# A change to a kernel

A Trainium2 kernel in raw Bass for eight cores. Each change is traced through the code before it is run; then its result is given, and at the end why.

## The inputs

From the reference program:

~~~python
kernel_name = 'mk_sandwich_d1_jaxref_2048_734a41'
def setup_inputs(seed: int = 0):
    np.random.seed(seed)
    _w = jnp.asarray
    def _L0_attn_setup():
        import jax, jax.numpy as jnp
        import numpy as np
        B, S, D, H = (2, 2048, 2048, 16)
        HD = D // H
        key = jax.random.key(seed)
        ks = jax.random.split(key, 5)
        scale = 0.02
        return {'hidden_states': jax.random.normal(ks[0], (B, S, D), dtype=jnp.float32), 'Wqkv_w': jax.random.normal(ks[1], (3 * D, D), dtype=jnp.float32) * scale, 'Wqkv_b': jax.random.normal(ks[2], (3 * D,), dtype=jnp.float32) * scale, 'out_w': jax.random.normal(ks[3], (D, D), dtype=jnp.float32) * scale, 'out_b': jax.random.normal(ks[4], (D,), dtype=jnp.float32) * scale}
    _L0_attn_in = _L0_attn_setup()
    def _L0_ffn_setup():
        import jax, jax.numpy as jnp
        import numpy as np
        LHS_BITS = 8
        RHS_BITS = 8
        def fake_quant(x, bits, axes):
            qmax = 2.0 ** (bits - 1) - 1.0
            amax = jnp.max(jnp.abs(x), axis=axes, keepdims=True)
            scale = jnp.where(amax > 0, amax / qmax, jnp.ones_like(amax))
            q = jnp.clip(jnp.round(x / scale), -qmax, qmax) * scale
            return x + jax.lax.stop_gradient(q - x)
        key = jax.random.key(seed)
        k1, k2, k3 = jax.random.split(key, 3)
        B, S, D, F = (4, 2048, 2048, 2048)
        x = jax.random.normal(k1, (B, S, D), dtype=jnp.float32)
        kernel = jax.random.normal(k2, (D, F), dtype=jnp.float32) * (1.0 / np.sqrt(D))
        bias = jax.random.normal(k3, (F,), dtype=jnp.float32) * 0.02
        return {'x': x, 'kernel': kernel, 'bias': bias}
    _L0_ffn_in = _L0_ffn_setup()
    _d = {
        "L0_attn_hidden_states": _L0_attn_in["hidden_states"],
        "L0_attn_Wqkv_w": _L0_attn_in["Wqkv_w"],
        "L0_attn_Wqkv_b": _L0_attn_in["Wqkv_b"],
        "L0_attn_out_w": _L0_attn_in["out_w"],
        "L0_attn_out_b": _L0_attn_in["out_b"],
        "L0_ffn_kernel": _L0_ffn_in["kernel"],
        "L0_ffn_bias": _L0_ffn_in["bias"],
    }
    _x0 = _d["L0_attn_hidden_states"]
    _d["L0_attn_hidden_states"] = jax.random.normal(jax.random.fold_in(jax.random.key(seed), 1), (4, 4096, 2048), dtype=_x0.dtype)
    del _x0
    return _d
~~~

## The kernel

This version passes the check below. Parts that the changes do not touch are left out, as marked.

~~~python
import numpy as np
from contextlib import ExitStack
import concourse.bass as bass
import concourse.mybir as mybir
from concourse.bass_utils import run_bass_kernel_spmd
F32 = mybir.dt.float32
BF16 = mybir.dt.bfloat16
I32 = mybir.dt.int32
AF = mybir.ActivationFunctionType
OP = mybir.AluOpType
AX = mybir.AxisListType.X
B, S, D, H, HD = 4, 4096, 2048, 16, 128
TA, TO = 4096, 2048
DC = 16
SMS = 0.08838834764831845
NCORE = 8
def v_group(t, vg):
    if vg >= 2:
        return 256 + 32 * (vg - 2) + t
    if t >= 16:
        return 224 + 16 * vg + t - 16
    return 4 * vg + t if t < 4 else 2 * t + vg
def v_count(n):
    return n if n < 32 else n - 192
Q0, K0 = 32, 96
G_CHUNKS = [3, 3, 3, 3, 2, 3, 3, 3, 3, 3, 3]
G_FIRST = [sum(G_CHUNKS[:g]) for g in range(11)]
NG = 11
DEN_G = 4
NT = 64
HEADROOM = 60.0
ROUND = 12582912.0
def build_program():
    nc = bass.Bass("TRN2", target_bir_lowering=False)
    x_in = nc.dram_tensor("x", [TA, D], F32, kind="ExternalInput").ap()
    wqk = nc.dram_tensor("wqk", [128, 32 * 2048], F32, kind="ExternalInput").ap()
    wv_d = nc.dram_tensor("wv", [128, 4 * 8192], F32, kind="ExternalInput").ap()
    wo_d = nc.dram_tensor("wo", [128, 16 * 2048], F32, kind="ExternalInput").ap()
    kern_d = nc.dram_tensor("kern", [128, 16 * 2048], F32, kind="ExternalInput").ap()
    kernT_d = nc.dram_tensor("kernT", [128, 16 * 2048], F32, kind="ExternalInput").ap()
    bqkv_d = nc.dram_tensor("bqkv", [128, 48], F32, kind="ExternalInput").ap()
    bvrow_d = nc.dram_tensor("bvrow", [1, 2048], F32, kind="ExternalInput").ap()
    obrow_d = nc.dram_tensor("obrow", [1, 2048], F32, kind="ExternalInput").ap()
    fbrow_d = nc.dram_tensor("fbrow", [1, 2048], F32, kind="ExternalInput").ap()
    out_d = nc.dram_tensor("out", [TO, D], F32, kind="ExternalOutput").ap()
    khh = nc.dram_tensor("khh", [H, 128, TA], BF16, kind="Internal").ap()
    vhh = nc.dram_tensor("vhh", [32, 128, 2048], BF16, kind="Internal").ap()
    qhh = nc.dram_tensor("qhh", [H, 128, TO], BF16, kind="Internal").ap()
    ctxh = nc.dram_tensor("ctxh", [H, 128, TO], BF16, kind="Internal").ap()
    sksh = nc.dram_tensor("sksh", [2048], F32, kind="Internal").ap()
    skrh = nc.dram_tensor("skrh", [2048], F32, kind="Internal").ap()
    nqh = nc.dram_tensor("nqh", [H, TO], BF16, kind="Internal").ap()
    mkh = nc.dram_tensor("mkh", [4, 32], F32, kind="Internal").ap()
    nch = nc.dram_tensor("nch", [H, TO], BF16, kind="Internal").ap()
    bqh = nc.dram_tensor("bqh", [1, 2048], BF16, kind="Internal").ap()
    ctx = ExitStack()
    E = ctx.enter_context
    def sem(name):
        return E(nc.semaphore(name))
    def pair(name):
        return [sem(name + "0"), sem(name + "1")]
    stage_end = sem("stage_end")
    bias_ld, fb_ld = sem("bias_ld"), sem("fb_ld")
    kt_ld, kt_max = pair("kt_ld"), sem("kt_max")
    skale_ok, skale_st = sem("skale_ok"), sem("skale_st")
    const_ok, fbias_ok, fbias_st = sem("const_ok"), sem("fbias_ok"), sem("fbias_st")
    x_ld = pair("x_ld")
    ln1_v, ln1_s, ident_ok = sem("ln1_v"), sem("ln1_s"), sem("ident_ok")
    h1t_mm, h1t_ev = sem("h1t_mm"), sem("h1t_ev")
    w_ld = pair("w_ld")
    wv0_ld = [sem("wv0_ld%d" % i) for i in range(4)]
    wv_ld = [None, sem("wv1_ld"), sem("wv2_ld"), sem("wv3_ld")]
    bv_ld = sem("bv_ld")
    proj_mm, proj_ev = sem("proj_mm"), sem("proj_ev")
    qk_st = [sem("qk_st%d" % i) for i in range(4)]
    v_st = pair("v_st")
    sq_ok, nrm_mm, nrm_ev = sem("sq_ok"), sem("nrm_mm"), sem("nrm_ev")
    nq_st, kmax_ok, mk_st, bnd_ld = pair("nq_st"), sem("kmax_ok"), sem("mk_st"), sem("bnd_ld")
    bnd_v, bnd_s, shift_ok, shift_st = sem("bnd_v"), sem("bnd_s"), sem("shift_ok"), sem("shift_st")
    sk_ld = sem("sk_ld")
    k_ld, v_ld, q_ld = pair("k_ld"), pair("v_ld"), pair("q_ld")
    kern_ld, kern_q = sem("kern_ld"), sem("kern_q")
    s_mm, p_exp, pv_mm, ctx_ev = sem("s_mm"), sem("p_exp"), sem("pv_mm"), sem("ctx_ev")
    acc_ok, den_ok, den_mm, den_ev = sem("acc_ok"), sem("den_ok"), sem("den_mm"), sem("den_ev")
    ctx_st = [sem("ctx_st%d" % i) for i in range(4)]
    wo_ld = [sem("wo_ld%d" % i) for i in range(4)]
    ob_ld, bq_ld, ct_ld = sem("ob_ld"), sem("bq_ld"), pair("ct_ld")
    xr_ld = [sem("xr_ld%d" % i) for i in range(4)]
    out_mm, ffn_mm, xqt_mm, xqt_ev = sem("out_mm"), sem("ffn_mm"), sem("xqt_mm"), sem("xqt_ev")
    var_ok, rstd_ok, nm_ok, t_ok = sem("var_ok"), sem("rstd_ok"), sem("nm_ok"), sem("t_ok")
    m3_ok, c_ok, inv_ok, cs_ok, q_ok = sem("m3_ok"), sem("c_ok"), sem("inv_ok"), sem("cs_ok"), sem("q_ok")
    z_ev, zs_ok, zr_ok, ab_ok, u_ok = sem("z_ev"), sem("zs_ok"), sem("zr_ok"), sem("ab_ok"), sem("u_ok")
    out_ok, out_st = sem("out_ok"), pair("out_st")
    ones_f = E(nc.sbuf_tensor("ones_f", [1, 128], F32))
    ones_rbf = E(nc.sbuf_tensor("ones_rbf", [1, 128], BF16))
    epsv = E(nc.sbuf_tensor("epsv", [128, 1], F32))
    bqkv = E(nc.sbuf_tensor("bqkv_sb", [128, 48], F32))
    smal = E(nc.sbuf_tensor("smal", [128, 16], F32))
    sm1 = E(nc.sbuf_tensor("sm1", [1, 16], F32))
    skT = E(nc.sbuf_tensor("skT", [128, 16], F32))
    skpT = E(nc.sbuf_tensor("skpT", [128, 16], F32))
    skrT = E(nc.sbuf_tensor("skrT", [128, 16], F32))
    onesm = E(nc.sbuf_tensor("onesm", [128, 128], BF16))
    ident = E(nc.sbuf_tensor("ident", [128, 128], BF16))
    st1 = ExitStack()
    A1 = st1.enter_context
    h1fm = A1(nc.sbuf_tensor("h1fm", [128, 16 * 4096], BF16))
    wvb = [A1(nc.sbuf_tensor("wvb0", [128, 8192], BF16)), A1(nc.sbuf_tensor("wvb1", [128, 8192], BF16))]
    wfc = [A1(nc.sbuf_tensor("wfc0", [128, 2048], BF16)), A1(nc.sbuf_tensor("wfc1", [128, 2048], BF16))]
    bvB = A1(nc.sbuf_tensor("bvB", [128, 2048], BF16))
    qk = [A1(nc.sbuf_tensor("qk%d" % i, [128, 512], BF16)) for i in range(4)]
    sq = [A1(nc.sbuf_tensor("sq%d" % i, [128, 512], BF16)) for i in range(4)]
    vst = [A1(nc.sbuf_tensor("vst0", [128, 512], BF16)), A1(nc.sbuf_tensor("vst1", [128, 512], BF16))]
    nqrow = [A1(nc.sbuf_tensor("nqrow0", [128, 512], BF16)), A1(nc.sbuf_tensor("nqrow1", [128, 512], BF16))]
    nk2 = A1(nc.sbuf_tensor("nk2", [128, 32], F32))
    bn1 = A1(nc.sbuf_tensor("bn1", [128, 24], F32))
    mv1 = [A1(nc.sbuf_tensor("mv10", [128, 2], F32)), A1(nc.sbuf_tensor("mv11", [128, 2], F32))]
    nm1 = [A1(nc.sbuf_tensor("nm10", [128, 1], F32)), A1(nc.sbuf_tensor("nm11", [128, 1], F32))]
    rs1 = [A1(nc.sbuf_tensor("rs10", [128, 2], F32)), A1(nc.sbuf_tensor("rs11", [128, 2], F32))]
    st1x = ExitStack()
    xst = [st1x.enter_context(nc.sbuf_tensor("xst0", [128, 2048], F32)),
           st1x.enter_context(nc.sbuf_tensor("xst1", [128, 2048], F32))]
    h1t = st1x.enter_context(nc.sbuf_tensor("h1t", [128, 2048], BF16))
    st1x.close()
    ktst = [A1(nc.sbuf_tensor("ktst0", [128, 2048], F32)), A1(nc.sbuf_tensor("ktst1", [128, 2048], F32))]
    fb_row, bq_row = ktst[0][0:1, :], ktst[1][0:1, 0:1024].bitcast(BF16)
    kmax = A1(nc.sbuf_tensor("kmax", [128, 9], F32))
    bndq = A1(nc.sbuf_tensor("bndq", [128, 256], BF16))
    bnd = A1(nc.sbuf_tensor("bnd", [128, 256], F32))
    shift = A1(nc.sbuf_tensor("shift", [128, 256], BF16))
    st1.close()
    ps3 = ExitStack()
    psS = [ps3.enter_context(nc.psum_tensor("psS0", [128, 1536], F32)),
           ps3.enter_context(nc.psum_tensor("psS1", [128, 1536], F32))]
    psO = [ps3.enter_context(nc.psum_tensor("psO0", [128, 512], F32)),
           ps3.enter_context(nc.psum_tensor("psO1", [128, 512], F32))]
    ps3.close()
    ps1 = ExitStack()
    psT = ps1.enter_context(nc.psum_tensor("psT", [128, 2048], BF16))
    psN = [ps1.enter_context(nc.psum_tensor("psN0", [128, 512], F32)),
           ps1.enter_context(nc.psum_tensor("psN1", [128, 512], F32))]
    ps1.close()
    psY = E(nc.psum_tensor("psY", [128, 2048], F32))
    ps4 = ExitStack()
    psQ = ps4.enter_context(nc.psum_tensor("psQ", [128, 2048], BF16))
    ps4.close()
    psF = E(nc.psum_tensor("psF", [128, 2048], F32))
    psB = [psF[:, k * 512:(k + 1) * 512] for k in range(4)]
    st3a = ExitStack()
    kq = st3a.enter_context(nc.sbuf_tensor("kq", [128, 16 * 2048], BF16))
    wob3 = st3a.enter_context(nc.sbuf_tensor("wob3", [128, 8192], BF16))
    ctxt0 = st3a.enter_context(nc.sbuf_tensor("ctxt0", [128, 2048], BF16))
    st3 = ExitStack()
    A3 = st3.enter_context
    Kh = [A3(nc.sbuf_tensor("Kh0", [128, 4096], BF16))]
    Vh = [A3(nc.sbuf_tensor("Vh0", [128, 4096], BF16))]
    Qh = [A3(nc.sbuf_tensor("Qh0", [128, 2048], BF16))]
    negc = [A3(nc.sbuf_tensor("negc0", [128, 2048], BF16))]
    SKb = A3(nc.sbuf_tensor("SKb", [128, 2048], F32))
    RSKb = A3(nc.sbuf_tensor("RSKb", [128, 2048], F32))
    kst = A3(nc.sbuf_tensor("kst0", [128, 2048], F32))
    Kh.append(A3(nc.sbuf_tensor("Kh1", [128, 4096], BF16)))
    Vh.append(A3(nc.sbuf_tensor("Vh1", [128, 4096], BF16)))
    Qh.append(A3(nc.sbuf_tensor("Qh1", [128, 2048], BF16)))
    negc.append(A3(nc.sbuf_tensor("negc1", [128, 2048], BF16)))
    P = [A3(nc.sbuf_tensor("P%d" % i, [128, 3072 if i < 5 else 1536], BF16)) for i in range(6)]
    acc = A3(nc.sbuf_tensor("acc", [128, 3072], BF16))
    acc2 = A3(nc.sbuf_tensor("acc2", [128, 1536], BF16))
    acc3 = A3(nc.sbuf_tensor("acc3", [128, 512], BF16))
    accb = A3(nc.sbuf_tensor("accb", [128, 512], BF16))
    ctxst = [A3(nc.sbuf_tensor("ctxst0", [128, 512], BF16)), A3(nc.sbuf_tensor("ctxst1", [128, 512], BF16))]
    rden = A3(nc.sbuf_tensor("rden", [128, 512], F32))
    st3.close()
    st4 = ExitStack()
    A4 = st4.enter_context
    wob = [A4(nc.sbuf_tensor("wob%d" % i, [128, 8192], BF16)) for i in range(3)] + [wob3]
    ctxt = [ctxt0, A4(nc.sbuf_tensor("ctxt1", [128, 2048], BF16))]
    xt = [A4(nc.sbuf_tensor("xt%d" % i, [128, 2048], BF16)) for i in range(4)]
    xc = A4(nc.sbuf_tensor("xc", [128, 2048], F32))
    xq = A4(nc.sbuf_tensor("xq", [128, 2048], BF16))
    xqT = A4(nc.sbuf_tensor("xqT", [128, 2048], BF16))
    zt = [A4(nc.sbuf_tensor("zt0", [128, 2048], F32)), A4(nc.sbuf_tensor("zt1", [128, 2048], F32))]
    zq = A4(nc.sbuf_tensor("zq", [128, 2048], BF16))
    bqB = A4(nc.sbuf_tensor("bqB", [128, 2048], BF16))
    obr = A4(nc.sbuf_tensor("obr", [128, 512], BF16))
    bnO = A4(nc.sbuf_tensor("bnO", [128, 24], F32))
    bnX = A4(nc.sbuf_tensor("bnX", [128, 24], F32))
    bnZ = A4(nc.sbuf_tensor("bnZ", [128, 24], F32))
    mvO = A4(nc.sbuf_tensor("mvO", [128, 2], F32))
    mvX = A4(nc.sbuf_tensor("mvX", [128, 2], F32))
    mvZ = A4(nc.sbuf_tensor("mvZ", [128, 2], F32))
    var2 = A4(nc.sbuf_tensor("var2", [128, 2], F32))
    rstd2 = A4(nc.sbuf_tensor("rstd2", [128, 2], F32))
    nm = A4(nc.sbuf_tensor("nm", [128, 1], F32))
    m3 = A4(nc.sbuf_tensor("m3", [128, 1], F32))
    r3 = A4(nc.sbuf_tensor("r3", [128, 2], F32))
    amax = A4(nc.sbuf_tensor("amax", [128, 2], F32))
    sx = [A4(nc.sbuf_tensor("sx0", [128, 1], F32)), A4(nc.sbuf_tensor("sx1", [128, 1], F32))]
    zmax = A4(nc.sbuf_tensor("zmax", [128, 8], F32))
    za = A4(nc.sbuf_tensor("za", [128, 1], F32))
    zb = A4(nc.sbuf_tensor("zb", [128, 1], F32))
    st4.close()
    st3a.close()
    def sync_program(e):
        def load_ctx(i):
            e.dma_start(ctxt[i % 2][:].rearrange("p (h t) -> p h t", h=H),
                        ctxh[:, :, i * 128:(i + 1) * 128].transpose([1, 0, 2])).then_inc(ct_ld[i % 2], 16)
        def store_out(j):
            e.wait_ge(out_ok, j + 1)
            e.dma_start(out_d[j * 128:(j + 1) * 128, :], zt[j % 2][:]).then_inc(out_st[j % 2], 16)
        def load_x(i):
            if i >= 2:
                e.wait_ge(ln1_s, i - 1)
            e.dma_start(xst[i % 2][:], x_in[i * 128:(i + 1) * 128, :]).then_inc(x_ld[i % 2], 16)
        def store_v(t, vg):
            m = v_count(v_group(t, vg))
            e.wait_ge(proj_ev, v_group(t, vg) + 1)
            e.dma_start(vhh[t][:, vg * 512:(vg + 1) * 512], vst[m % 2][:]).then_inc(v_st[m % 2], 16)
        def store_norms(head):
            e.wait_ge(nrm_ev, head + 1)
            e.dma_start(nqh[head:head + 1, :].rearrange("o (r f) -> (o r) f", r=4),
                        nqrow[head % 2][0:128:32, :]).then_inc(nq_st[head % 2], 16)
# ... lines 223 to 267 left out
        e.dma_start(sksh.rearrange("(c p) -> p c", p=128), skpT[:],
                    allow_slow_non_contiguous=True).then_inc(skale_st, 16)
        e.dma_start(skrh.rearrange("(c p) -> p c", p=128), skrT[:],
                    allow_slow_non_contiguous=True).then_inc(skale_st, 16)
        e.wait_ge(kmax_ok, 1)
        e.dma_start(mkh[:], nk2[0:128:32, :]).then_inc(mk_st, 16)
# ... lines 274 to 277 left out
        for head in range(H):
            e.dma_start(kmax[head * 8:(head + 1) * 8, 0:8].rearrange("p (r c) -> p r c", r=4),
                        mkh[:, 2 * head:2 * head + 2].partition_broadcast(8),
                        allow_slow_non_contiguous=True).then_inc(bnd_ld, 16)
        for t in range(16, 32):
            store_v(t, 0)
        e.wait_ge(fbias_ok, 1)
        e.dma_start(bqh[:], bq_row).then_inc(fbias_st, 16)
        e.wait_ge(shift_ok, 1)
        e.dma_start(nch.rearrange("h (b f) -> (h b) f", b=8), shift[:]).then_inc(shift_st, 16)
        for t in range(16, 32):
            store_v(t, 1)
# ... lines 290 to 301 left out
        def load_head(h):
            p = h % 2
            if h >= 2:
                e.wait_ge(pv_mm, 4 * NG * (h - 1))
            e.dma_start(Kh[p][:], khh[h][:, :]).then_inc(k_ld[p], 16)
            e.dma_start(Vh[p][:], vhh[:, :, h * 128:(h + 1) * 128].transpose([1, 0, 2])).then_inc(v_ld[p], 16)
            e.dma_start(Qh[p][:], qhh[h][:, :]).then_inc(q_ld[p], 16)
            e.dma_start(negc[p][0:96:32, :], nch[h:h + 1, :].broadcast_to([3, TO])).then_inc(q_ld[p], 16)
        load_head(0)
        e.dma_start(SKb[:], sksh.rearrange("(o f) -> o f", o=1).broadcast_to([128, 2048])).then_inc(sk_ld, 16)
        e.dma_start(RSKb[:], skrh.rearrange("(o f) -> o f", o=1).broadcast_to([128, 2048])).then_inc(sk_ld, 16)
        for t in range(NT):
            h, qt = t // 4, t % 4
            if t % 3 == 0 and t < 48:
                if t >= 3:
                    e.wait_ge(kern_q, t // 3)
                e.dma_start(kst[:], kern_d[:, t // 3 * 2048:(t // 3 + 1) * 2048]).then_inc(kern_ld, 16)
            if qt == 0 and h + 1 < H:
                load_head(h + 1)
            e.wait_ge(ctx_ev, t + 1)
            e.dma_start(ctxh[h, :, qt * 512:(qt + 1) * 512], ctxst[t % 2][:]).then_inc(ctx_st[qt], 16)
            if t == 60:
                e.wait_ge(ctx_st[0], 256)
                load_ctx(0)
        e.wait_ge(stage_end, 8)
        e.dma_start(bqB[:], bqh.broadcast_to([128, 2048])).then_inc(bq_ld, 16)
        for i in range(1, 16):
            if i % 4 == 0:
                e.wait_ge(ctx_st[i // 4], 256)
            if i >= 2:
                e.wait_ge(out_mm, 4 * (i - 1))
            load_ctx(i)
            if i >= 4:
                store_out(i - 4)
# ... lines 336 to 339 left out
    def gpsimd_program(e):
# ... lines 341 to 344 left out
        for k in range(4):
            e.dma_start(wvb[0][:, k * 2048:(k + 1) * 2048], wv_d[:, k * 2048:(k + 1) * 2048]).then_inc(wv0_ld[k], 16)
        e.dma_start(bvB[:], bvrow_d[:].broadcast_to([128, 2048])).then_inc(bv_ld, 16)
        e.wait_ge(x_ld[1], 32)
        e.dma_start(wvb[1][:], wv_d[:, 8192:16384]).then_inc(wv_ld[1], 16)
        e.wait_ge(x_ld[0], 16 * 7)
        for fc in range(32):
            if fc >= 2:
                e.wait_ge(proj_mm, Q0 + 4 * (fc - 1) if fc <= 17 else K0 + 8 * (fc - 17))
            e.dma_start(wfc[fc % 2][:], wqk[:, fc * 2048:(fc + 1) * 2048]).then_inc(w_ld[fc % 2], 16)
        e.wait_ge(proj_mm, v_group(31, 0) + 1)
# ... lines 356 to 361 left out
        def load_wo(fg):
            e.dma_start(wob[fg][:].rearrange("p (dc f) -> p dc f", dc=16),
                        wo_v[:, :, fg * 512:(fg + 1) * 512]).then_inc(wo_ld[fg], 16)
        load_wo(3)
        e.wait_ge(pv_mm, 4 * NG * 15)
        e.wait_ge(kern_q, 16)
        load_wo(0)
# ... lines 369 to 376 left out
    def tensor_program(e):
        def turn(i):
            e.wait_ge(ln1_s, i + 1)
            if i >= 1:
                e.wait_ge(h1t_ev, i)
            for dc in range(DC):
                tr = e.transpose(psT[:, dc * 128:(dc + 1) * 128], h1t[:, dc * 128:(dc + 1) * 128], ident[:])
            tr.then_inc(h1t_mm, 1)
        def project_v(t, vg):
            n = v_group(t, vg)
            e.wait_ge(h1t_ev, t + 1)
            if n >= 4:
                e.wait_ge(proj_ev, n - 3)
            for dc in range(DC):
                if n == 0 and dc % 4 == 0:
                    e.wait_ge(wv0_ld[dc // 4], 16)
                mm = e.matmul(psB[n % 4], h1fm[:, dc * 4096 + t * 128:dc * 4096 + (t + 1) * 128],
                              wvb[vg % 2][:, dc * 512:(dc + 1) * 512], start=(dc == 0), stop=(dc == DC - 1))
            mm.then_inc(proj_mm, 1)
        def project_qk(n, fc, tt):
            e.wait_ge(proj_ev, n - 3)
            for dc in range(DC):
                mm = e.matmul(psB[n % 4], wfc[fc % 2][:, dc * 128:(dc + 1) * 128],
                              h1fm[:, dc * 4096 + tt * 512:dc * 4096 + (tt + 1) * 512],
                              start=(dc == 0), stop=(dc == DC - 1))
            mm.then_inc(proj_mm, 1)
        def norms(u):
            e.wait_ge(sq_ok, u + 1)
            if u >= 2:
                e.wait_ge(nrm_ev, u - 1)
            for k in range(4):
                mm = e.matmul(psN[u % 2][32 * k:32 * k + 32, :], onesm[:, 0:32], sq[k][:],
                              start=True, stop=True, tile_position=(0, 32 * k), skip_group_check=True)
            mm.then_inc(nrm_mm, 1)
        e.wait_ge(ident_ok, 1)
        turn(0)
# ... lines 413 to 433 left out
        for fc in range(16):
            e.wait_ge(w_ld[fc % 2], 16 * (8 + fc // 2 + 1))
            if fc == 0:
                e.wait_ge(h1t_ev, 32)
            for half in range(2):
                for tt in range(4 * half, 4 * half + 4):
                    project_qk(K0 + 8 * fc + tt, fc, tt)
                norms(15 + 2 * fc + half)
        for t in range(16, 32):
            project_v(t, 0)
# ... lines 444 to 453 left out
        def values(n):
            t, g = n // NG, n % NG
            h = t // 4
            if g == 0:
                if t >= 2:
                    e.wait_ge(ctx_ev, t - 1)
                if t % 4 == 0:
                    e.wait_ge(v_ld[h % 2], 16 * (h // 2 + 1))
            for j in range(G_CHUNKS[g]):
                kc = G_FIRST[g] + j
                col = j * 512 + (G_CHUNKS[g - 1] * 512 if g % 2 else 0)
                mm = e.matmul(psO[t % 2][:], Vh[h % 2][:, kc * 128:(kc + 1) * 128], P[g // 2][:, col:col + 512],
                              start=(kc == 0), stop=(kc == 31), skip_group_check=True)
            mm.then_inc(pv_mm, 1)
        n = 0
        for t in range(NT):
            h, qt = t // 4, t % 4
            p = h % 2
            if qt == 0:
                e.wait_ge(k_ld[p], 16 * (h // 2 + 1))
                e.wait_ge(q_ld[p], 32 * (h // 2 + 1))
            for g in range(NG):
                if n >= 2:
                    e.wait_ge(p_exp, n - 1)
                if t >= 1 and g == DEN_G:
                    e.wait_ge(den_ok, t)
                    e.matmul(psS[n % 2][:, 1024:1536], onesm[:], accb[:], start=True, stop=True).then_inc(den_mm, 1)
                if t >= 1 and g == DEN_G + 2:
                    e.wait_ge(den_ev, t)
                for j in range(G_CHUNKS[g]):
                    r = 32 * j
                    e.matmul(psS[n % 2][:, j * 512:(j + 1) * 512], onesm[r:r + 1, :],
                             negc[p][r:r + 1, qt * 512:(qt + 1) * 512], start=True, stop=False)
                for j in range(G_CHUNKS[g]):
                    kc = G_FIRST[g] + j
                    mm = e.matmul(psS[n % 2][:, j * 512:(j + 1) * 512], Kh[p][:, kc * 128:(kc + 1) * 128],
                                  Qh[p][:, qt * 512:(qt + 1) * 512], start=False, stop=True)
                mm.then_inc(s_mm, 1)
                if n >= 2:
                    values(n - 2)
                n += 1
        e.wait_ge(p_exp, n)
        values(n - 2)
        values(n - 1)
        e.wait_ge(den_ok, NT)
        e.matmul(psS[0][:, 1024:1536], onesm[:], accb[:], start=True, stop=True).then_inc(den_mm, 1)
        e.drain().then_inc(stage_end, 1)
        e.wait_ge(stage_end, 8)
        e.wait_ge(ob_ld, 16)
        for i in range(18):
            if i < 16:
# ... lines 505 to 507 left out
                for fg in range(4):
                    r = 32 * fg
                    e.matmul(psY[:, fg * 512:(fg + 1) * 512], onesm[r:r + 1, :], obr[r:r + 1, :],
                             start=True, stop=False, tile_position=(r, 0))
                for fg in range(4):
                    e.wait_ge(wo_ld[fg], 16)
                    for dc in range(DC):
                        mm = e.matmul(psY[:, fg * 512:(fg + 1) * 512], ctxt[i % 2][:, dc * 128:(dc + 1) * 128],
                                      wob[fg][:, dc * 512:(dc + 1) * 512], start=False, stop=(dc == DC - 1))
                    mm.then_inc(out_mm, 1)
            if i >= 2:
                j = i - 2
                e.wait_ge(xqt_ev, 2 * (j + 1))
                for fg in range(4):
                    if j >= 1:
                        e.wait_ge(z_ev, 4 * (j - 1) + fg + 1)
                    for dc in range(DC):
                        mm = e.matmul(psF[:, fg * 512:(fg + 1) * 512], xqT[:, dc * 128:(dc + 1) * 128],
                                      kq[:, dc * 2048 + fg * 512:dc * 2048 + (fg + 1) * 512],
                                      start=(dc == 0), stop=(dc == DC - 1))
                    mm.then_inc(ffn_mm, 1)
            if 1 <= i <= 16:
                e.wait_ge(q_ok, i)
# ... lines 531 to 536 left out
    def vector_program(v):
# ... lines 538 to 540 left out
        v.memset(smal[:], 0.0)
        v.memset(onesm[:], 1.0)
        v.memset(sm1[:], 0.0).then_inc(const_ok, 1)
        def layer_norm(i):
            v.wait_ge(x_ld[i % 2], 16 * (i // 2 + 1))
            if i >= 2:
                v.wait_ge(ln1_s, i - 1)
            for c in range(4):
                v.bn_stats(bn1[:, c * 6:(c + 1) * 6], xst[i % 2][:, c * 512:(c + 1) * 512])
            v.drain()
            v.bn_aggr(mv1[i % 2][:], bn1[:])
            v.drain()
            v.tensor_scalar_mul(nm1[i % 2][:], mv1[i % 2][:, 0:1], -1.0).then_inc(ln1_v, 1)
            v.drain()
        def evict_v(t, vg):
            n = v_group(t, vg)
            m = v_count(n)
            if m >= 2:
                v.wait_ge(v_st[m % 2], 16 * (m // 2))
            v.wait_ge(proj_mm, n + 1)
            v.tensor_add(vst[m % 2][:], psB[n % 4], bvB[:, vg * 512:(vg + 1) * 512]).then_inc(proj_ev, 1)
        def evict_qk(n, fc):
            if n >= Q0 + 4:
                v.wait_ge(qk_st[n % 4], 16 * ((n - Q0) // 4))
            v.wait_ge(proj_mm, n + 1)
            if n % 4 == 0:
                v.drain()
            v.tensor_scalar(qk[n % 4][:], psB[n % 4], bqkv[:, fc:fc + 1], None, OP.add).then_inc(proj_ev, 1)
        def squares(u):
            if u >= 1:
                v.wait_ge(nrm_mm, u)
            v.drain()
            for k in range(4):
                sqr = v.tensor_mul(sq[k][:], qk[k][:], qk[k][:])
            sqr.then_inc(sq_ok, 1)
        def keep_norms(u):
            v.wait_ge(nrm_mm, u + 1)
            if u < 16:
                if u >= 2:
                    v.wait_ge(nq_st[u % 2], 16 * (u // 2))
                v.tensor_copy(nqrow[u % 2][:], psN[u % 2][:]).then_inc(nrm_ev, 1)
            else:
                v.reduce_max(nk2[:, u - 16:u - 15], psN[u % 2][:], axis=AX).then_inc(nrm_ev, 1)
        layer_norm(0)
# ... lines 585 to 610 left out
        for fc in range(16):
            for half in range(2):
                u = 16 + 2 * fc + half
                for tt in range(4 * half, 4 * half + 4):
                    evict_qk(K0 + 8 * fc + tt, 16 + fc)
                squares(u)
                keep_norms(u - 1)
            v.wait_ge(kt_ld[fc % 2], 16 * (fc // 2 + 1))
            v.reduce_max(skT[:, fc:fc + 1], ktst[fc % 2][:], axis=AX,
                         apply_absolute_value=True).then_inc(kt_max, 1)
        v.drain()
        v.tensor_scalar_max(skT[:], skT[:], 1e-30)
        v.drain()
        v.reciprocal(skrT[:], skT[:])
        v.drain()
        v.tensor_scalar_mul(skrT[:], skrT[:], 127.0)
# ... lines 627 to 631 left out
        v.wait_ge(fb_ld, 16)
        v.reduce_max(sm1[0:1, 0:1], fb_row, axis=AX, apply_absolute_value=True)
        v.drain()
        v.tensor_scalar(sm1[0:1, 1:2], sm1[0:1, 0:1], 1.0 / 127.0, 1e-30, OP.mult, OP.max)
        v.drain()
        v.reciprocal(sm1[0:1, 2:3], sm1[0:1, 1:2])
        v.drain()
        v.tensor_scalar(fb_row, fb_row, sm1[0:1, 2:3], None, OP.mult)
# ... lines 640 to 644 left out
        for t in range(19, 32):
            evict_v(t, 0)
            if t == 24:
                v.wait_ge(bnd_ld, 16 * 17)
                v.reduce_max(kmax[:, 8:9], kmax[:, 0:8], axis=AX)
                v.drain()
                v.tensor_scalar(bnd[:], bndq[:], kmax[:, 8:9], 1e-12, OP.mult, OP.max).then_inc(bnd_v, 1)
            if t == 28:
                v.wait_ge(bnd_s, 1)
# ... lines 654 to 661 left out
        v.wait_ge(sk_ld, 32)
        def quant_kernel(h, step):
            if step == 0:
                v.wait_ge(kern_ld, 16 * (h + 1))
                v.tensor_mul(kst[:], kst[:], RSKb[:])
                v.drain()
            elif step == 1:
                v.tensor_scalar(kst[:], kst[:], ROUND, ROUND, OP.add, OP.subtract)
                v.drain()
            elif step == 2:
                v.tensor_mul(kq[:, h * 2048:(h + 1) * 2048], kst[:], SKb[:]).then_inc(kern_q, 1)
        def normalise_context(t, slot):
            h, qt = t // 4, t % 4
            v.wait_ge(den_mm, t + 1)
            v.drain()
            v.tensor_copy(rden[:], psS[slot][:, 1024:1536]).then_inc(den_ev, 1)
            v.drain()
            v.reciprocal(rden[:], rden[:])
            v.wait_ge(pv_mm, NG * (t + 1))
            if t >= 2:
                v.wait_ge(ctx_st[(t - 2) % 4], 16 * ((t - 2) // 4 + 1))
            v.drain()
            v.tensor_mul(ctxst[t % 2][:], psO[t % 2][:], rden[:]).then_inc(ctx_ev, 1)
        for t in range(NT):
            n = t * NG
            if t >= 1:
                normalise_context(t - 1, (n + DEN_G) % 2)
            v.wait_ge(p_exp, n + 4)
            v.tensor_add(acc[:], P[0][:], P[1][:]).then_inc(acc_ok, 1)
            if t < 48:
                quant_kernel(t // 3, t % 3)
            v.wait_ge(p_exp, n + 6)
            v.drain()
            v.tensor_add(acc[:, 0:2560], acc[:, 0:2560], P[2][:, 0:2560]).then_inc(acc_ok, 1)
            v.wait_ge(p_exp, n + 8)
            v.drain()
            v.tensor_add(acc[:], acc[:], P[3][:]).then_inc(acc_ok, 1)
            v.wait_ge(p_exp, n + 10)
            v.drain()
            v.tensor_add(acc[:], acc[:], P[4][:]).then_inc(acc_ok, 1)
            v.drain()
            v.tensor_add(acc2[:], acc[:, 0:1536], acc[:, 1536:3072])
            v.wait_ge(p_exp, n + 11)
            v.drain()
            v.tensor_add(acc2[:], acc2[:], P[5][:]).then_inc(acc_ok, 1)
            v.drain()
            v.tensor_add(acc3[:], acc2[:, 0:512], acc2[:, 512:1024])
            v.drain()
            v.tensor_add(accb[:], acc3[:], acc2[:, 1024:1536]).then_inc(den_ok, 1)
        normalise_context(NT - 1, 0)
        v.drain().then_inc(stage_end, 1)
        v.wait_ge(stage_end, 8)
        v.memset(var2[:], 1.0)
        v.wait_ge(bq_ld, 16)
        def stats(into, of, c):
            return v.bn_stats(into[:, c * 6:(c + 1) * 6], of[:, c * 512:(c + 1) * 512])
        def project_stats(i, c):
            if i < 16:
                v.wait_ge(out_mm, 4 * i + c + 1)
                stats(bnO, psY, c)
        def relu_scale(j):
            v.drain()
            v.reduce_max(zmax[:, 4:5], zmax[:, 0:4], axis=AX)
            v.drain()
            v.tensor_scalar(zmax[:, 5:6], zmax[:, 4:5], 1.0 / 127.0, 1e-30, OP.mult, OP.max)
            v.drain()
            v.reciprocal(zmax[:, 6:7], zmax[:, 5:6]).then_inc(zs_ok, 1)
        def input_scale(j):
            v.wait_ge(c_ok, j + 1)
            v.reduce_max(amax[:, 0:1], xc[:], axis=AX, apply_absolute_value=True)
            v.drain()
            v.tensor_scalar(amax[:, 0:1], amax[:, 0:1], 1.0 / 127.0, 1e-30, OP.mult, OP.max)
            v.drain()
            v.reciprocal(amax[:, 1:2], amax[:, 0:1]).then_inc(inv_ok, 1)
            v.tensor_mul(sx[j % 2][:], amax[:, 0:1], r3[:, 1:2])
        def round_input(j):
            v.wait_ge(cs_ok, j + 1)
            if j >= 1:
                v.wait_ge(xqt_mm, 2 * j)
            v.tensor_scalar(xq[:], xc[:], ROUND, ROUND, OP.add, OP.subtract).then_inc(q_ok, 1)
        def round_output(j):
            v.wait_ge(zr_ok, j + 1)
            v.tensor_scalar(zq[:], zt[j % 2][:], ROUND, ROUND, OP.add, OP.subtract)
            v.drain()
            for c in range(4):
                stats(bnZ, zq, c)
        def variances(i):
            v.drain()
            if i < 16:
                v.bn_aggr(mvO[:], bnO[:])
            if i >= 3:
                v.bn_aggr(mvZ[:], bnZ[:])
            v.drain()
            if i < 16:
                v.tensor_copy(var2[:, 0:1], mvO[:, 1:2])
            if i >= 3:
                v.tensor_scalar(var2[:, 1:2], mvZ[:, 1:2], zmax[:, 5:6], zmax[:, 5:6], OP.mult, OP.mult)
            v.drain().then_inc(var_ok, 1)
        def evict_ffn(j, c):
            if 0 <= j < 16:
                z = zt[j % 2][:, c * 512:(c + 1) * 512]
                if j >= 2 and c == 0:
                    v.wait_ge(out_st[j % 2], 16 * (j // 2))
                v.wait_ge(ffn_mm, 4 * j + c + 1)
                v.scalar_tensor_tensor(z, psF[:, c * 512:(c + 1) * 512], sx[j % 2][:, 0:1],
                                       bqB[:, c * 512:(c + 1) * 512], OP.mult, OP.add).then_inc(z_ev, 1)
                v.drain()
                v.reduce_max(zmax[:, c:c + 1], z, axis=AX)
# ... lines 770 to 811 left out
    def scalar_program(s):
        h1fm_v = h1fm[:].rearrange("p (c t) -> p c t", c=16)
        def move_h1(i):
            s.wait_ge(h1t_mm, i + 1)
            s.activation(h1fm_v[:, :, i * 128:(i + 1) * 128], psT[:].rearrange("p (c t) -> p c t", c=16),
                         AF.Copy).then_inc(h1t_ev, 1)
        s.wait_ge(const_ok, 1)
        for i in range(33):
            if i >= 16:
                move_h1(i - 1)
            if i < 32:
# ... lines 823 to 825 left out
                s.drain()
                s.activation(rs[:, 0:1], rs[:, 0:1], AF.Exp, scale=-0.5)
                s.drain()
                s.activation(rs[:, 1:2], nm_i[:], AF.Identity, scale=rs[:, 0:1])
# ... lines 830 to 838 left out
        s.drain()
        s.activation(bnd[:], bnd[:], AF.Exp, scale=0.5).then_inc(bnd_s, 1)
        s.drain().then_inc(stage_end, 1)
        s.wait_ge(stage_end, 5)
        n = 0
        for t in range(NT):
            h, qt = t // 4, t % 4
            for g in range(NG):
                s.wait_ge(s_mm, n + 1)
                if t >= 1 and g in (0, 4, 6, 8, 10):
                    s.wait_ge(acc_ok, 5 * (t - 1) + (1 if g == 0 else g // 2))
                w = G_CHUNKS[g] * 512
                col = G_CHUNKS[g - 1] * 512 if g % 2 else 0
                s.activation(P[g // 2][:, col:col + w], psS[n % 2][:, 0:w], AF.Exp,
                             scale=SMS).then_inc(p_exp, 1)
                n += 1
        s.drain().then_inc(stage_end, 1)
        s.wait_ge(stage_end, 8)
        xqT_v = xqT[:].rearrange("p (k f) -> p k f", k=2)
        for i in range(19):
# ... lines 859 to 869 left out
            if i < 16 or j >= 0:
                s.wait_ge(var_ok, i + 1)
                s.activation(rstd2[:], var2[:], AF.Ln, bias=epsv[:, 0:1])
                s.drain()
                s.activation(rstd2[:], rstd2[:], AF.Exp, scale=-0.5).then_inc(rstd_ok, 1)
            if i < 16:
                s.wait_ge(nm_ok, i + 1)
# ... lines 877 to 880 left out
            if i < 16:
# ... lines 882 to 884 left out
                s.drain()
                s.activation(r3[:, 1:2], r3[:, 0:1], AF.Exp, scale=-0.5).then_inc(c_ok, 1)
    with nc.Block() as blk:
        @blk.sync
        def _(eng):
            sync_program(eng)
        @blk.gpsimd
        def _(eng):
            gpsimd_program(eng)
        @blk.tensor
        def _(eng):
            tensor_program(eng)
        @blk.vector
        def _(eng):
            vector_program(eng)
        @blk.scalar
        def _(eng):
            scalar_program(eng)
# ... lines 903 to 932 left out
def kernel(L0_attn_hidden_states, L0_attn_Wqkv_w, L0_attn_Wqkv_b,
# ... lines 934 to 941 left out
    for c in range(NCORE):
        seq, half = c // 2, c % 2
        own = x[seq, half * 2048:(half + 1) * 2048, :]
        par = x[seq, (1 - half) * 2048:(2 - half) * 2048, :]
# ... lines 946 to 952 left out
        seq, half = c // 2, c % 2
# ... lines 954 to 956 left out
~~~

## The check

Each version is built for the chip and then run in the instruction-level simulator with its race detector on. The run must end, and the outputs must be finite and agree with the reference within bounds. A version can fail by a data race, a semaphore race, a deadlock, NaN or inf, wrong values, a read of memory that it has not written, or a refusal by the build. The simulator fills memory that was never written with NaN and refuses most reads of bytes that still belong to an earlier tile.

## Change 1, to the kernel above

~~~diff
--- before.py
+++ after.py
@@ -23,10 +23,9 @@
 def v_count(n):
     return n if n < 32 else n - 192
 Q0, K0 = 32, 96
-G_CHUNKS = [3, 3, 3, 3, 2, 3, 3, 3, 3, 3, 3]
-G_FIRST = [sum(G_CHUNKS[:g]) for g in range(11)]
-NG = 11
-DEN_G = 4
+NG = 16
+NP = 8
+DEN_P = 4
 NT = 64
 HEADROOM = 60.0
 ROUND = 12582912.0
@@ -52,6 +51,7 @@
     nqh = nc.dram_tensor("nqh", [H, TO], BF16, kind="Internal").ap()
     mkh = nc.dram_tensor("mkh", [4, 32], F32, kind="Internal").ap()
     nch = nc.dram_tensor("nch", [H, TO], BF16, kind="Internal").ap()
+    rdh = nc.dram_tensor("rdh", [NT, 512], F32, kind="Internal").ap()
     bqh = nc.dram_tensor("bqh", [1, 2048], BF16, kind="Internal").ap()
     ctx = ExitStack()
     E = ctx.enter_context
@@ -81,7 +81,8 @@
     k_ld, v_ld, q_ld = pair("k_ld"), pair("v_ld"), pair("q_ld")
     kern_ld, kern_q = sem("kern_ld"), sem("kern_q")
     s_mm, p_exp, pv_mm, ctx_ev = sem("s_mm"), sem("p_exp"), sem("pv_mm"), sem("ctx_ev")
-    acc_ok, den_ok, den_mm, den_ev = sem("acc_ok"), sem("den_ok"), sem("den_mm"), sem("den_ev")
+    acc_ok, den_ok, den_mm = sem("acc_ok"), sem("den_ok"), sem("den_mm")
+    raw_ok, rd_ok, rd_st, rd_ld = sem("raw_ok"), sem("rd_ok"), sem("rd_st"), sem("rd_ld")
     ctx_st = [sem("ctx_st%d" % i) for i in range(4)]
     wo_ld = [sem("wo_ld%d" % i) for i in range(4)]
     ob_ld, bq_ld, ct_ld = sem("ob_ld"), sem("bq_ld"), pair("ct_ld")
@@ -130,8 +131,7 @@
     shift = A1(nc.sbuf_tensor("shift", [128, 256], BF16))
     st1.close()
     ps3 = ExitStack()
-    psS = [ps3.enter_context(nc.psum_tensor("psS0", [128, 1536], F32)),
-           ps3.enter_context(nc.psum_tensor("psS1", [128, 1536], F32))]
+    psS = [ps3.enter_context(nc.psum_tensor("psS%d" % i, [128, 1024], F32)) for i in range(3)]
     psO = [ps3.enter_context(nc.psum_tensor("psO0", [128, 512], F32)),
            ps3.enter_context(nc.psum_tensor("psO1", [128, 512], F32))]
     ps3.close()
@@ -163,13 +163,14 @@
     Vh.append(A3(nc.sbuf_tensor("Vh1", [128, 4096], BF16)))
     Qh.append(A3(nc.sbuf_tensor("Qh1", [128, 2048], BF16)))
     negc.append(A3(nc.sbuf_tensor("negc1", [128, 2048], BF16)))
-    P = [A3(nc.sbuf_tensor("P%d" % i, [128, 3072 if i < 5 else 1536], BF16)) for i in range(6)]
-    acc = A3(nc.sbuf_tensor("acc", [128, 3072], BF16))
-    acc2 = A3(nc.sbuf_tensor("acc2", [128, 1536], BF16))
-    acc3 = A3(nc.sbuf_tensor("acc3", [128, 512], BF16))
+    P = [A3(nc.sbuf_tensor("P%d" % i, [128, 2048], BF16)) for i in range(NP)]
+    acc = A3(nc.sbuf_tensor("acc", [128, 2048], BF16))
+    acc2 = A3(nc.sbuf_tensor("acc2", [128, 1024], BF16))
     accb = A3(nc.sbuf_tensor("accb", [128, 512], BF16))
     ctxst = [A3(nc.sbuf_tensor("ctxst0", [128, 512], BF16)), A3(nc.sbuf_tensor("ctxst1", [128, 512], BF16))]
-    rden = A3(nc.sbuf_tensor("rden", [128, 512], F32))
+    raw = [A3(nc.sbuf_tensor("raw0", [128, 512], F32)), A3(nc.sbuf_tensor("raw1", [128, 512], F32))]
+    rdT = [A3(nc.sbuf_tensor("rdT0", [128, 4], F32)), A3(nc.sbuf_tensor("rdT1", [128, 4], F32))]
+    rdB = [A3(nc.sbuf_tensor("rdB0", [128, 512], F32)), A3(nc.sbuf_tensor("rdB1", [128, 512], F32))]
     st3.close()
     st4 = ExitStack()
     A4 = st4.enter_context
@@ -306,7 +307,16 @@
             e.dma_start(Kh[p][:], khh[h][:, :]).then_inc(k_ld[p], 16)
             e.dma_start(Vh[p][:], vhh[:, :, h * 128:(h + 1) * 128].transpose([1, 0, 2])).then_inc(v_ld[p], 16)
             e.dma_start(Qh[p][:], qhh[h][:, :]).then_inc(q_ld[p], 16)
-            e.dma_start(negc[p][0:96:32, :], nch[h:h + 1, :].broadcast_to([3, TO])).then_inc(q_ld[p], 16)
+            e.dma_start(negc[p][0:128:32, :], nch[h:h + 1, :].broadcast_to([4, TO])).then_inc(q_ld[p], 16)
+        def spread_inverse(t):
+            e.wait_ge(rd_ok, t + 1)
+            e.dma_start(rdh[t].rearrange("(c p) -> p c", p=128), rdT[t % 2][:],
+                        allow_slow_non_contiguous=True).then_inc(rd_st, 16)
+            e.wait_ge(rd_st, 16 * (t + 1))
+            e.dma_start(rdB[t % 2][:], rdh[t:t + 1, :].broadcast_to([128, 512])).then_inc(rd_ld, 16)
+        def store_ctx(t):
+            e.wait_ge(ctx_ev, t + 1)
+            e.dma_start(ctxh[t // 4, :, t % 4 * 512:(t % 4 + 1) * 512], ctxst[t % 2][:]).then_inc(ctx_st[t % 4], 16)
         load_head(0)
         e.dma_start(SKb[:], sksh.rearrange("(o f) -> o f", o=1).broadcast_to([128, 2048])).then_inc(sk_ld, 16)
         e.dma_start(RSKb[:], skrh.rearrange("(o f) -> o f", o=1).broadcast_to([128, 2048])).then_inc(sk_ld, 16)
@@ -318,11 +328,14 @@
                 e.dma_start(kst[:], kern_d[:, t // 3 * 2048:(t // 3 + 1) * 2048]).then_inc(kern_ld, 16)
             if qt == 0 and h + 1 < H:
                 load_head(h + 1)
-            e.wait_ge(ctx_ev, t + 1)
-            e.dma_start(ctxh[h, :, qt * 512:(qt + 1) * 512], ctxst[t % 2][:]).then_inc(ctx_st[qt], 16)
-            if t == 60:
-                e.wait_ge(ctx_st[0], 256)
-                load_ctx(0)
+            if t >= 1:
+                spread_inverse(t - 1)
+            if t >= 2:
+                store_ctx(t - 2)
+        e.wait_ge(ctx_st[0], 256)
+        load_ctx(0)
+        store_ctx(NT - 2)
+        store_ctx(NT - 1)
         e.wait_ge(stage_end, 8)
         e.dma_start(bqB[:], bqh.broadcast_to([128, 2048])).then_inc(bq_ld, 16)
         for i in range(1, 16):
@@ -456,47 +469,64 @@
             h = t // 4
             if g == 0:
                 if t >= 2:
-                    e.wait_ge(ctx_ev, t - 1)
+                    e.wait_ge(rd_ok, t - 1)
                 if t % 4 == 0:
                     e.wait_ge(v_ld[h % 2], 16 * (h // 2 + 1))
-            for j in range(G_CHUNKS[g]):
-                kc = G_FIRST[g] + j
-                col = j * 512 + (G_CHUNKS[g - 1] * 512 if g % 2 else 0)
-                mm = e.matmul(psO[t % 2][:], Vh[h % 2][:, kc * 128:(kc + 1) * 128], P[g // 2][:, col:col + 512],
+            for j in range(2):
+                kc = 2 * g + j
+                mm = e.matmul(psO[t % 2][:], Vh[h % 2][:, kc * 128:(kc + 1) * 128],
+                              P[g // 2][:, g % 2 * 1024 + j * 512:g % 2 * 1024 + (j + 1) * 512],
                               start=(kc == 0), stop=(kc == 31), skip_group_check=True)
             mm.then_inc(pv_mm, 1)
-        n = 0
+        def scores(n):
+            t, g = n // NG, n % NG
+            p, qt = t // 4 % 2, t % 4
+            for j in range(2):
+                kc = 2 * g + j
+                mm = e.matmul(psS[n % 3][:, j * 512:(j + 1) * 512], Kh[p][:, kc * 128:(kc + 1) * 128],
+                              Qh[p][:, qt * 512:(qt + 1) * 512], start=False, stop=True)
+            mm.then_inc(s_mm, 1)
+        def shifts(n, half):
+            t = n // NG
+            p, qt = t // 4 % 2, t % 4
+            for j in range(2):
+                r = 64 * half + 32 * j
+                e.matmul(psS[n % 3][:, j * 512:(j + 1) * 512], onesm[r:r + 1, :],
+                         negc[p][r:r + 1, qt * 512:(qt + 1) * 512], start=True, stop=False,
+                         tile_position=(r, 0))
         for t in range(NT):
             h, qt = t // 4, t % 4
             p = h % 2
             if qt == 0:
                 e.wait_ge(k_ld[p], 16 * (h // 2 + 1))
                 e.wait_ge(q_ld[p], 32 * (h // 2 + 1))
-            for g in range(NG):
+            for m in range(NP):
+                n = t * NG + 2 * m
+                if t >= 1 and m == DEN_P:
+                    e.wait_ge(raw_ok, t)
+                    e.wait_ge(den_ok, t)
+                    for c in range(4):
+                        mm = e.matmul(psO[(t - 1) % 2][:, c:c + 1], accb[:, c * 128:(c + 1) * 128],
+                                      onesm[:, 0:1], start=True, stop=True, skip_group_check=True)
+                    mm.then_inc(den_mm, 1)
+                if n >= 4:
+                    e.wait_ge(p_exp, n - 2)
+                shifts(n, 0)
                 if n >= 2:
                     e.wait_ge(p_exp, n - 1)
-                if t >= 1 and g == DEN_G:
-                    e.wait_ge(den_ok, t)
-                    e.matmul(psS[n % 2][:, 1024:1536], onesm[:], accb[:], start=True, stop=True).then_inc(den_mm, 1)
-                if t >= 1 and g == DEN_G + 2:
-                    e.wait_ge(den_ev, t)
-                for j in range(G_CHUNKS[g]):
-                    r = 32 * j
-                    e.matmul(psS[n % 2][:, j * 512:(j + 1) * 512], onesm[r:r + 1, :],
-                             negc[p][r:r + 1, qt * 512:(qt + 1) * 512], start=True, stop=False)
-                for j in range(G_CHUNKS[g]):
-                    kc = G_FIRST[g] + j
-                    mm = e.matmul(psS[n % 2][:, j * 512:(j + 1) * 512], Kh[p][:, kc * 128:(kc + 1) * 128],
-                                  Qh[p][:, qt * 512:(qt + 1) * 512], start=False, stop=True)
-                mm.then_inc(s_mm, 1)
+                shifts(n + 1, 1)
+                scores(n)
+                scores(n + 1)
+                if n >= 4:
+                    values(n - 3)
                 if n >= 2:
                     values(n - 2)
-                n += 1
+        n = NT * NG
         e.wait_ge(p_exp, n)
-        values(n - 2)
-        values(n - 1)
+        for k in (3, 2, 1):
+            values(n - k)
         e.wait_ge(den_ok, NT)
-        e.matmul(psS[0][:, 1024:1536], onesm[:], accb[:], start=True, stop=True).then_inc(den_mm, 1)
+        e.matmul(psS[0][:, 0:512], onesm[:], accb[:], start=True, stop=True).then_inc(den_mm, 1)
         e.drain().then_inc(stage_end, 1)
         e.wait_ge(stage_end, 8)
         e.wait_ge(ob_ld, 16)
@@ -670,45 +700,47 @@
                 v.drain()
             elif step == 2:
                 v.tensor_mul(kq[:, h * 2048:(h + 1) * 2048], kst[:], SKb[:]).then_inc(kern_q, 1)
-        def normalise_context(t, slot):
-            h, qt = t // 4, t % 4
+        def keep_context(t):
+            v.wait_ge(pv_mm, NG * (t + 1))
+            v.tensor_copy(raw[t % 2][:], psO[t % 2][:]).then_inc(raw_ok, 1)
+        def invert_sums(t):
             v.wait_ge(den_mm, t + 1)
-            v.drain()
-            v.tensor_copy(rden[:], psS[slot][:, 1024:1536]).then_inc(den_ev, 1)
-            v.drain()
-            v.reciprocal(rden[:], rden[:])
-            v.wait_ge(pv_mm, NG * (t + 1))
+            v.reciprocal(rdT[t % 2][:], psO[t % 2][:, 0:4]).then_inc(rd_ok, 1)
+        def normalise_context(t):
+            v.wait_ge(rd_ld, 16 * (t + 1))
             if t >= 2:
                 v.wait_ge(ctx_st[(t - 2) % 4], 16 * ((t - 2) // 4 + 1))
             v.drain()
-            v.tensor_mul(ctxst[t % 2][:], psO[t % 2][:], rden[:]).then_inc(ctx_ev, 1)
+            v.tensor_mul(ctxst[t % 2][:], raw[t % 2][:], rdB[t % 2][:]).then_inc(ctx_ev, 1)
+            v.drain()
         for t in range(NT):
             n = t * NG
             if t >= 1:
-                normalise_context(t - 1, (n + DEN_G) % 2)
+                keep_context(t - 1)
             v.wait_ge(p_exp, n + 4)
             v.tensor_add(acc[:], P[0][:], P[1][:]).then_inc(acc_ok, 1)
-            if t < 48:
-                quant_kernel(t // 3, t % 3)
-            v.wait_ge(p_exp, n + 6)
-            v.drain()
-            v.tensor_add(acc[:, 0:2560], acc[:, 0:2560], P[2][:, 0:2560]).then_inc(acc_ok, 1)
-            v.wait_ge(p_exp, n + 8)
-            v.drain()
-            v.tensor_add(acc[:], acc[:], P[3][:]).then_inc(acc_ok, 1)
-            v.wait_ge(p_exp, n + 10)
-            v.drain()
-            v.tensor_add(acc[:], acc[:], P[4][:]).then_inc(acc_ok, 1)
-            v.drain()
-            v.tensor_add(acc2[:], acc[:, 0:1536], acc[:, 1536:3072])
-            v.wait_ge(p_exp, n + 11)
-            v.drain()
-            v.tensor_add(acc2[:], acc2[:], P[5][:]).then_inc(acc_ok, 1)
-            v.drain()
-            v.tensor_add(acc3[:], acc2[:, 0:512], acc2[:, 512:1024])
-            v.drain()
-            v.tensor_add(accb[:], acc3[:], acc2[:, 1024:1536]).then_inc(den_ok, 1)
-        normalise_context(NT - 1, 0)
+            if t >= 2:
+                normalise_context(t - 2)
+            for m in range(2, NP):
+                v.wait_ge(p_exp, n + 2 * m + 2)
+                v.drain()
+                v.tensor_add(acc[:], acc[:], P[m][:]).then_inc(acc_ok, 1)
+                if m == 2 and t < 48:
+                    quant_kernel(t // 3, t % 3)
+                if m == DEN_P and t >= 1:
+                    invert_sums(t - 1)
+            v.drain()
+            v.tensor_add(acc2[:], acc[:, 0:1024], acc[:, 1024:2048])
+            v.drain()
+            if t >= 1:
+                v.wait_ge(den_mm, t)
+            v.tensor_add(accb[:], acc2[:, 0:512], acc2[:, 512:1024]).then_inc(den_ok, 1)
+        normalise_context(NT - 2)
+        v.wait_ge(den_mm, NT)
+        v.reciprocal(rdB[(NT - 1) % 2][:], psS[0][:, 0:512])
+        v.wait_ge(pv_mm, NG * NT)
+        v.drain()
+        v.tensor_mul(ctxst[(NT - 1) % 2][:], psO[(NT - 1) % 2][:], rdB[(NT - 1) % 2][:]).then_inc(ctx_ev, 1)
         v.drain().then_inc(stage_end, 1)
         v.wait_ge(stage_end, 8)
         v.memset(var2[:], 1.0)
@@ -845,11 +877,9 @@
             h, qt = t // 4, t % 4
             for g in range(NG):
                 s.wait_ge(s_mm, n + 1)
-                if t >= 1 and g in (0, 4, 6, 8, 10):
-                    s.wait_ge(acc_ok, 5 * (t - 1) + (1 if g == 0 else g // 2))
-                w = G_CHUNKS[g] * 512
-                col = G_CHUNKS[g - 1] * 512 if g % 2 else 0
-                s.activation(P[g // 2][:, col:col + w], psS[n % 2][:, 0:w], AF.Exp,
+                if t >= 1 and g % 2 == 0 and g != 2:
+                    s.wait_ge(acc_ok, 7 * (t - 1) + max(1, g // 2))
+                s.activation(P[g // 2][:, g % 2 * 1024:(g % 2 + 1) * 1024], psS[n % 3][:], AF.Exp,
                              scale=SMS).then_inc(p_exp, 1)
                 n += 1
         s.drain().then_inc(stage_end, 1)
~~~

### Trace

1. Hunks in order.
 - Constants: `NG` becomes 16, with `NP = 8` and `DEN_P = 4`; the chunk tables go.
 - DRAM `rdh` is new. `den_ev` leaves; `raw_ok`, `rd_ok`, `rd_st`, `rd_ld` arrive.
 - PSUM: `psS` becomes three tiles of 1024 fp32.
 - SBUF: `P` is eight tiles of 2048 bf16, `acc` and `acc2` shrink, `acc3` and `rden` go, and `raw`, `rdT`, `rdB` come as pairs.
 - Sync: `negc` goes to four rows; `spread_inverse` and `store_ctx` are new, with a new tail.
 - Tensor: two chunks per group, groups in pairs, sums into `psO` columns 0 to 3.
 - Vector: `keep_context`, `invert_sums`, a new `normalise_context` and a separate tail for tile 63.
 - Scalar: new `acc_ok` counts and slot `n % 3`.

2. Space. `psS` takes 3 x 2 banks and `psO` 2, which is exactly eight.
 SBUF in bytes: `kq`, `wob3`, `ctxt0` take 86016. `Kh`, `Vh`, `Qh`, `negc` take 49152. `SKb`, `RSKb`, `kst` take 24576. `P` takes 32768, `acc` 4096, `acc2` 2048, `accb` 1024, `ctxst` 2048, `raw` 4096, `rdT` 32, `rdB` 4096. The sum is 209952.
 The permanent tensors add about 1800, giving about 211750 of the 212992 that the Trainium skill's SBUF page gives as usable (about 208 KiB). Small padding still fits.

3. Does a score slot get overwritten before its exp? Group n uses slot n % 3, last used by n-3. At n = 4, `e.wait_ge(p_exp, n - 2)` asks 2, so exp 1 is done, which frees slot 1. Group 5 takes slot 2, last used by group 2, and `e.wait_ge(p_exp, n - 1)` asks 3. At n = 2, group 3 takes slot 0 and the wait asks 1. All closed by those two waits.

4. Are all value groups issued once? n = 2 issues 0; n = 4 issues 1 and 2; n = 1022 issues 1019 and 1020; the tail issues 1021, 1022, 1023. Each needs exp k, and `p_exp >= n - 1` covers k = n-2. Total 1024, so `pv_mm` reaches 16 x 64.

5. P reuse. Vector raises `acc_ok` once for P0+P1 and once for each m of 2 to 7, seven per tile. Scalar at t = 1 waits 1 at g = 0, 2 at g = 4 and 7 at g = 14, each the add that read that tile; g = 2 rests on g = 0. The matmul readers of tile t-1 precede the score matmul that raised `s_mm`, and the TensorE page states matmuls complete in program order.

6. `psO`. Tile t-1 finishes its values at m = 1 of tile t. `keep_context(t-1)` copies the bank and raises `raw_ok`; the four sum matmuls wait `raw_ok >= t` and `den_ok >= t`. `invert_sums` waits `den_mm`, and the next values in that bank wait `rd_ok`: tile t asks t-1, which is the inverse of tile t-2. So the bank is never read and written together. Column c of the sums holds queries 128c+p, matching `"(c p) -> p c"`.

7. Can the engines block in a ring? In tile t, vector needs `pv_mm` 16t, issued at m = 1 after exp 16t, which needs only the previous tile's adds. `den_mm` t is issued at m = 4 before scores 16t+8, while vector asks for it after `p_exp` 16t+10. Sync iteration t waits `rd_ok` t (vector tile t, m = 4), then `ctx_ev` t-1 (earlier in vector tile t). The kern load precedes both. No ring is seen.

8. Inverse buffers. `rdT[t % 2]` is rewritten two tiles later; before that vector waited `rd_ld`, and sync had issued that load only after `rd_st`. `rdB` for t is loaded after `rd_ok` t+1, later than the drained `normalise_context(t-2)`. `rd_ld` has one DMA outstanding, because `rd_ok` t+1 follows vector's wait for `rd_ld` 16t. `raw` is reused after the drain that ends `normalise_context`.

9. New operands. `negc` rows 0, 32, 64, 96 are all written by the four-row DMA, and `onesm` is full height; row positions 0 to 96 are legal. The four row tiles of one pair of groups write separate banks; a slot's next group writes its banks from other row tiles, behind the waits of step 3. `load_head` and the visible `load_wo(0)` wait use `4 * NG`, which scales with the new `NG`. The rest of the gpsimd loads is left out.

10. `ctxst` reuse in the loop. `normalise_context(t)` has `v.wait_ge(ctx_st[(t - 2) % 4], 16 * ((t - 2) // 4 + 1))` before writing `ctxst[t % 2]`. At t = 2 that is `ctx_st[0] >= 16`; at t = 62 it is `ctx_st[0] >= 256`, the store of tile 60. Closed for tiles up to 62.

11. Does the tail for tile 63 keep that wait? The old code called `normalise_context(NT - 1, 0)`, which waited `ctx_st[1] >= 256`, the store of tile 61. The new tail has `v.wait_ge(den_mm, NT)`, a reciprocal, `v.wait_ge(pv_mm, NG * NT)`, `v.drain()`, then `v.tensor_mul(ctxst[(NT - 1) % 2][:], ...)`. It writes `ctxst[1]`, the buffer of tile 61. No `ctx_st[1]` wait appears.

12. Could another wait order it? `store_ctx(61)` is issued in sync iteration 63, after `spread_inverse(62)`. Vector's last waits on sync are `rd_ld >= 1008`, raised by the load issued before that store, and `ctx_st[0] >= 256`, the store of tile 60. `den_mm` 64 depends on `accb`, and `pv_mm` 1024 on exps; neither depends on the store. The drain covers vector only. The DMA page says completion is not FIFO per issuing engine, and here the awaited DMA is the earlier one in any case. Nothing orders the DMA's read of `ctxst[1]` against the multiply's write.

13. The sync tail itself is sound: `ctx_st[0]` reaches 256 from t = 60, stored in iteration 62, and tiles 62 and 63 are stored after `load_ctx(0)`.

14. Forecast: the build fits, the pipeline runs, and the only fault found is the missing store wait before the final write to `ctxst[1]`. It is an unordered DMA read against a VectorE write on every schedule, although the data may often come out right. The race detector should report a data race.

Verdict before the run: it fails with a data race (chance of passing: 6 in 100).

### Result

The version failed with a data race.

~~~text
RaceCondition: Single-core race (core 0)
WRITE(ctxst1) without proper synchronization with prior op READ(ctxst1) that updates ctx_st1 to 256, but this WRITE only waited on ctx_st1 >= 240. The prior op is SDMA packets on HWDGE queue of SP (qSPDynamicHW) engines 0,1,2,3,4,5,6,7,8,9,10,11,12,13,14,15 (#677 on engine 0).
Prior Instruction I-1345 :  SP DMACopy out=[dt.bfloat16@ctxh_set+3932672:[[2048, 128], [1, 512]]] in=[dt.bfloat16@ctxst1_set:[[512, 128], [1, 512]]] queue=qSPDynamicHW mode=Copy oob_is_err=True cce_op=AluOpType.bypass single_packet=False ant_dge_precooked=True  update:S[ctx_st1]+=16
Current Instruction I-22320 : DVE TensorTensor out=[dt.bfloat16@ctxst1_set:[[512, 128], [1, 512]]] in=[dt.float32@psO1_set:[[512, 128], [1, 512]], dt.float32@rdB1_set:[[512, 128], [1, 512]]] op=AluOpType.mult  update:S[ctx_ev]++1
~~~

## Trying a fix

Steps 11 and 12 found this: the message's READ of `ctxst1` is the tile 61 store, raising `ctx_st1` to 256; the WRITE is the tail multiply, behind only the 240 awaited for tile 59. The tail needs tile 61's store wait back.

~~~diff
--- before.py
+++ after.py
@@ -740,4 +740,5 @@
         v.reciprocal(rdB[(NT - 1) % 2][:], psS[0][:, 0:512])
         v.wait_ge(pv_mm, NG * NT)
+        v.wait_ge(ctx_st[(NT - 3) % 4], 16 * ((NT - 3) // 4 + 1))
         v.drain()
         v.tensor_mul(ctxst[(NT - 1) % 2][:], psO[(NT - 1) % 2][:], rdB[(NT - 1) % 2][:]).then_inc(ctx_ev, 1)
~~~

With `NT` = 64 the added line waits for `ctx_st[1] >= 256`, the completion of all sixteen stores on that semaphore, tile 61's included. Sync issues that store in iteration 63, needing `rd_ok` 63 and `ctx_ev` 62, both raised earlier by vector, so no ring forms. No space or count changes. The loop's other stores keep their waits. The remaining risk is a later fault in stage four or in a left-out part. Chance of passing: 90 in 100.

The patched version passed the check.

The run confirms that the added wait for the store of tile 61 cures the race, and that it hid no second fault that the check finds; it was not run on a chip. It adds only the order that the passing kernel had: the last multiply can no longer overlap that store. Any place in the tail before the multiply would do, for instance before the reciprocal. The rest of change 1 stays.

## Why change 1 failed

The rule comes from the code: a rewrite of `ctxst[t % 2]` must wait for the store that still reads that buffer. In the passing kernel, `normalise_context(NT - 1, 0)` made that wait for the last tile too. The Trainium skill's DMA page makes the full count the sign that all the data has landed.

A chip has no ordering here either, so tile 63 could replace bytes that the store of tile 61 has not yet read. Sync issues that store right after the `rdB` load of tile 62, for which vector waits before the tail's multiply, so corruption is possible rather than certain (not run).

The trace in hindsight. The forecast was right, and by the real cause. Step 11 decided it, by comparing the removed call with the new tail; step 12 then excluded the other waits, with `rd_ld` at 16 x 63 = 1008 and `ctx_st[0]` at 256 for tile 60. The space sum of step 2 comes out again at 209952 bytes. The patched version adds only the wait and passes, so in the simulator the doubts about space, rings and buffer reuse in steps 2 to 9 are settled. Step 9 left the unprinted gpsimd loads open and did not rest on them.

To carry over. When a change peels the last trip of a loop into its own tail, list every wait that the loop's function made, and check that the tail still waits for the DMA store reading the double buffer which it overwrites.
